# A change to a kernel

A Trainium2 kernel in Tile. Each change is traced through the code before it is run; then its result is given, and at the end why.

## The inputs

From the reference program:

~~~python
kernel_name = 'mk_gnn_preln_d4_gnn_r16_9c8155'
~~~

The reference program's inputs, by name, type and shape:

~~~text
x: float32 [3125, 64]
src: int32 [100000]
dst: int32 [100000]
edge_attr_64: float32 [100000, 64]
L0_gnn_W: float32 [8, 64, 64]
L0_gnn_a: float32 [8, 128, 1]
L0_gnn_merge_kernel: float32 [512, 64]
L1_gnn_w1_l: float32 [64, 64]
L1_gnn_b1: float32 [64]
L1_gnn_w1_r: float32 [64, 64]
L1_gnn_w2_l: float32 [64, 64]
L1_gnn_b2: float32 [64]
L1_gnn_w2_r: float32 [64, 64]
L2_gnn_W: float32 [64, 128]
L2_gnn_b: float32 [64]
L3_gnn_W_att: float32 [64, 512]
L3_gnn_att_src: float32 [8, 64]
L3_gnn_att_dst: float32 [8, 64]
L3_gnn_bias_att: float32 [64]
L3_gnn_W1: float32 [64, 128]
L3_gnn_b1: float32 [128]
L3_gnn_W2: float32 [128, 64]
L3_gnn_b2: float32 [64]
L3_gnn_ln1_g: float32 [64]
L3_gnn_ln1_b: float32 [64]
L3_gnn_ln2_g: float32 [64]
L3_gnn_ln2_b: float32 [64]
~~~

## The kernel

This version passes the check below. Parts that the changes do not touch are left out, as marked.

~~~python
from contextlib import ExitStack, contextmanager
import concourse.bass as bass
import concourse.tile as tile
from concourse import mybir
F32 = mybir.dt.float32
BF = mybir.dt.bfloat16
F8 = mybir.dt.float8e4
I16 = mybir.dt.int16
I32 = mybir.dt.int32
AF = mybir.ActivationFunctionType
ALU = mybir.AluOpType
AX = mybir.AxisListType
PSUM = bass.MemoryType.PSUM
DRAM = bass.MemoryType.DRAM
N, E, D, H = 3125, 100000, 64, 8
P = 128
NB = 25
# ... lines 18 to 28 left out
class Nodes:
# ... lines 30 to 32 left out
    def scope(self, bufs=2):
        with self.tc.tile_pool(name="n_work", bufs=1) as self.work, \
                self.tc.tile_pool(name="n_psum", bufs=bufs, space=PSUM) as self.psum:
            yield
    def basics(self):
# ... lines 38 to 40 left out
        self.ident = pool.tile([P, P], F32, name="ident")
# ... lines 42 to 44 left out
    def load_inputs(self):
# ... lines 46 to 54 left out
        asd = self.work.tile([H, 2 * D], F32, name="asd")
# ... lines 56 to 60 left out
    def load_weights(self):
        nc, w, pool = self.nc, self.w, self.pool
        W0, a0, M0, W3, asd, L2 = self.raw
# ... lines 64 to 68 left out
        self.V0d = pool.tile([P, H, D], F32, name="v0d")
        self.U0 = pool.tile([D, 2 * H], F32, name="u0")
        self.U3 = pool.tile([D, 2 * H], F32, name="u3")
        def heads(Wt, av, U, V):
# ... lines 73 to 80 left out
            WT = self.work.tile([D, H, D], F32, name="WT")
# ... lines 82 to 132 left out
    def ln(self, out, X, relu=False, g=None, b=None):
        nc = self.nc
        s = self.work.tile([P, NB], F32, name="ln_s")
        nc.vector.tensor_reduce(s, X, axis=AX.X, op=ALU.add)
# ... lines 137 to 142 left out
        nc.scalar.activation(v, v, AF.Sqrt, bias=self.eps, scale=1.0 / D)
# ... lines 144 to 171 left out
    def scores(self, h, U, name):
        hT = self.transposed(h, D, "hT")
        asd = self.pool.tile([P, NB, 2 * H], F32, name=name)
        self.linear([(hT, U)], 2 * H, lambda b0, b1, p: self.nc.vector.tensor_copy(asd[:, b0:b1, :], p))
        return asd
    def sage(self, out, A, S, bias, relu, resid=None):
# ... lines 178 to 199 left out
    def ffn(self, X, h, ao, pool=None):
# ... lines 201 to 218 left out
class General:
    def __init__(self, tc, nodes, ins, out, ctx):
        self.tc, self.nc, self.nd, self.ins, self.out = tc, tc.nc, nodes, ins, out
        nc = self.nc
        self.pool = ctx.enter_context(tc.tile_pool(name="g_pool", bufs=1))
        self.work = ctx.enter_context(tc.tile_pool(name="g_work", bufs=2))
        self.dr = ctx.enter_context(tc.tile_pool(name="g_dram", bufs=1, space=DRAM))
        self.psum = ctx.enter_context(tc.tile_pool(name="g_psum", bufs=1, space=PSUM))
# ... lines 227 to 245 left out
    def aggregate(self, tab, gkey, okey, att, width, done):
        nc, tc, work = self.nc, self.tc, self.work
        nc.gpsimd.iota(self.iob, pattern=[[1, P]], base=0, channel_multiplier=0,
                       allow_small_or_imprecise_dtypes=True)
        with tc.For_i(0, NP, P) as b:
# ... lines 251 to 253 left out
            with tc.For_i(0, NT, TJ) as t:
# ... lines 255 to 263 left out
                for j in range(TJ):
# ... lines 265 to 268 left out
                    if att == "outer":
                        m = work.tile([P, 2, 260], F32, name="g_m")
                        for s in range(2):
# ... lines 272 to 277 left out
                            nc.tensor.matmul(acc[s][:, :260], oh, m[:, s, :], start=False, stop=False,
                                             skip_group_check=True)
# ... lines 280 to 292 left out
        nc, work = self.nc, self.work
# ... lines 294 to 319 left out
        nc, work = self.nc, self.work
# ... lines 321 to 341 left out
    def run(self):
        nc, nd, dr, pool, work = self.nc, self.nd, self.dr, self.pool, self.work
        X = pool.tile([P, NB, D], F32, name="g_X")
        h = pool.tile([P, NB, D], F32, name="g_h")
        A = pool.tile([P, NB, P], F32, name="g_A")
        O = pool.tile([P, NB, D], F32, name="g_O")
# ... lines 348 to 354 left out
        nd.ln(h, X, relu=True)
# ... lines 356 to 359 left out
        def done0(b, acc):
            agg = work.tile([P, H, D], F32, name="g_agg")
            for s in range(2):
                den = work.tile([P, 4], F32, name="g_den")
# ... lines 364 to 379 left out
        nd.ln(h, X, relu=True)
# ... lines 381 to 387 left out
        for S, bias, last in ((nd.S1, "g1b1", False), (nd.S2, "g1b2", True)):
# ... lines 389 to 396 left out
        nd.ln(h, X, relu=True)
# ... lines 398 to 402 left out
        nd.ln(h, X, relu=True)
        to_dram(h)
        asd = nd.scores(h, nd.U3, "g_asd")
# ... lines 406 to 425 left out
        def done3(b, acc):
# ... lines 427 to 433 left out
            for s in range(2):
                v = agg[:, 4 * s:4 * s + 4, :]
                nc.vector.tensor_tensor(v, v, acc[s][:, :256].rearrange("p (h f) -> p h f", h=4), ALU.add)
                den = work.tile([P, 4], F32, name="g_den")
# ... lines 438 to 440 left out
                nc.vector.tensor_tensor(v, v, den[:, :, None].to_broadcast([P, 4, D]), ALU.mult)
# ... lines 442 to 445 left out
            nc.sync.dma_start(R[bass.ds(b, P), :], o)
        self.aggregate(T, "src", "dst", "outer", 260, done3)
        nc.sync.dma_start(O, rows(R))
        nd.ffn(X, h, O)
# ... lines 450 to 452 left out
WT = 5
CAP = WT * P
SLACK = 24
ELL = 72
NS = 3136
HALVES = ((0, 384, 768, 1152, 1536), (1536, 1920, 2304, 2688, NS))
F16 = mybir.dt.float16
class Fast:
    def __init__(self, tc, nodes, ins, out, pool, dbg=None):
        self.tc, self.nc, self.nd, self.ins, self.out, self.pool = tc, tc.nc, nodes, ins, out, pool
# ... lines 463 to 477 left out
    def consts(self):
# ... lines 479 to 481 left out
        self.identb = pool.tile([P, P], BF, name="identb")
        nc.vector.tensor_copy(self.identb, self.nd.ident)
        self.iotab = self.iota(pool, [P, P], BF, "iotab", [[1, P]])
# ... lines 485 to 488 left out
        nc.vector.tensor_scalar(self.sel, s4, self.iop, None, ALU.is_equal)
    def first_edge(self, work, dn, nb):
# ... lines 491 to 493 left out
        for i in range(nb):
            nc.vector.tensor_scalar(scr, self.frow, dn[:, i:i + 1], None, ALU.is_lt, ALU.add,
                                    accum_out=cnt[:, i:i + 1])
# ... lines 497 to 501 left out
        for i in range(nb):
# ... lines 503 to 506 left out
            nc.vector.tensor_scalar(scr[:, :P], gf, dn[:, i:i + 1], None, ALU.is_lt, ALU.add,
                                    accum_out=r[:, i:i + 1])
        nc.vector.scalar_tensor_tensor(r, k, float(P), r, ALU.mult, ALU.add)
        return r
    def setup(self, work, psum):
# ... lines 512 to 530 left out
        ones = work.tile([P, P], F32, name="ones")
        nc.vector.memset(ones, 1.0)
        pr = psum.tile([P, 2, P], F32, name="cb")
        for i in range(2):
            dg = work.tile([P, P], F32, name="dg", bufs=2)
            nc.vector.tensor_scalar(dg, self.nd.ident, rw[:, i:i + 1], None, ALU.mult)
            nc.tensor.matmul(pr[:, i, :], ones, dg, start=True, stop=True)
# ... lines 538 to 540 left out
        nc.vector.tensor_scalar(p5, self.iop, float(WT), None, ALU.mult)
# ... lines 542 to 545 left out
        nc.vector.tensor_scalar(dif, dif, float(CAP), None, ALU.is_gt, ALU.max, accum_out=self.flag())
# ... lines 547 to 553 left out
    def late_setup(self, work, pool):
# ... lines 555 to 565 left out
        nc.sync.dma_start(di, self.ins["dst"])
# ... lines 567 to 572 left out
        nc.vector.tensor_scalar(bad, self.lrel, 31.0, None, ALU.is_gt, ALU.max, accum_out=self.flag())
# ... lines 574 to 576 left out
        nc.vector.tensor_scalar(bad, self.drel, 0.0, None, ALU.is_lt, ALU.max, accum_out=self.flag())
        nc.vector.tensor_scalar(bad, self.drel, 63.0, None, ALU.is_gt, ALU.max, accum_out=self.flag())
# ... lines 579 to 581 left out
        db = work.tile([112, 7, P], BF, name="db")
# ... lines 583 to 603 left out
    def count_fetch(self, b):
        nw = P // CW
        ed = self.cw.tile([P, nw, WT, 2], F32, name="ed", bufs=3)
        for i in range(nw):
            self.gather(ed[:, i].rearrange("p a b -> p (a b)"), self.lkD,
                        self.widx[:, b * nw + i:b * nw + i + 1])
        return ed
    def count_window(self, ed, key, st, i):
# ... lines 612 to 620 stand in the diff
            nc.tensor.matmul(pc.rearrange("p d h -> p (d h)"), ol[:, k, :], ky, start=k == 0, stop=k == WT - 1)
        nc.scalar.copy(st[:, :, i * CW:(i + 1) * CW], pc.rearrange("p d h -> p h d"))
    def count_post(self, b, st):
        nc = self.nc
        for k, h0 in enumerate(range(0, NB, 8)):
            n = min(8, NB - h0)
            pt = self.cpsum.tile([P, 8, P], BF, name="tr")
            for q in range(n):
                nc.tensor.transpose(pt[:, q, :], st[:, h0 + q, :], self.identb)
            m = min(n * P, NS - h0 * P)
            nc.scalar.activation(self.CT[:, b, h0 * P:h0 * P + m], pt.rearrange("p a b -> p (a b)")[:, :m],
                                 AF.Copy, saturate=False)
# ... lines 633 to 640 stand in the diff
    def clip_lists(self, asd, pool, work, psum):
        nc = self.nc
        s2 = work.tile([P, 2, 2 * H], F32, name="cl_s")
        sq = work.tile([P, NB, 2 * H], F32, name="ab0")
        nc.scalar.activation(sq, asd, AF.Square)
        for i, t in enumerate((asd, sq)):
# ... lines 647 to 662 left out
        nc.vector.reciprocal(g, g)
# ... lines 664 to 674 left out
        nc.vector.tensor_tensor(sq, asd, thr[:, None, :].to_broadcast([P, NB, 2 * H]), ALU.is_gt)
# ... lines 676 to 691 left out
        rank = work.tile([P, 2, 8], F32, name="cl_r")
# ... lines 693 to 705 left out
        for i in range(2):
            oh = work.tile([P, 8, P], F32, name="cl_oh")
            nc.vector.tensor_tensor(oh, self.iota32w[:, None, :].to_broadcast([P, 8, P]),
                                    rank[:, i, :, None].to_broadcast([P, 8, P]), ALU.is_equal)
# ... lines 710 to 733 left out
        nc.vector.tensor_tensor(self.clsel, self.iota32w[:, None, :H].to_broadcast([P, 2, H]),
                                kf[:, :, None].to_broadcast([P, 2, H]), ALU.is_equal)
# ... lines 736 to 744 left out
    def clip_sums(self, h, work, psum):
        nc = self.nc
        CG = 5 * P
        cD = self.cw.tile([P, NB, P], F8, name="s8", bufs=1).rearrange("p h d -> p (h d)")[:, :NS]
# ... lines 749 to 754 left out
        yield
# ... lines 756 to 763 left out
        nc.scalar.activation(nF, as_, AF.Exp, scale=0.8)
        nc.scalar.activation(RS, as_, AF.Exp, scale=-0.2, bias=two)
        nc.scalar.activation(nB, ad_, AF.Exp)
        nc.vector.tensor_scalar(nF, nF, -1.0, None, ALU.mult)
        nc.vector.tensor_scalar(nB, nB, -1.0, None, ALU.mult)
        tab = self.asTD.rearrange("k (g c) -> (k g) c", c=CG)
# ... lines 770 to 781 stand in the diff
            for k in range(2):
                lo, hi = max(g * CG, HALVES[k][0]), min((g + 1) * CG, HALVES[k][-1])
                if lo < hi:
                    nc.vector.scalar_tensor_tensor(u[k][:, lo - HALVES[k][0]:hi - HALVES[k][0]],
                                                   F[:, lo - g * CG:hi - g * CG], 0.0, cD[:, lo:hi],
                                                   ALU.min, ALU.mult)
            yield
        cS = self.cw.tile([P, NB, P], F8, name="s8", bufs=1)
        cv = self.CD.rearrange("b p (h d) -> (b p h) d", d=P).bitcast(I32)
        for b in range(NB):
            self.gather(cS[:, b, :].bitcast(I32), cv, self.clcnt[:, b:b + 1])
        yield
# ... lines 794 to 807 stand in the diff
                    nc.tensor.transpose(pt[:, k, :], E[:, b0 + k, :], self.nd.ident)
                nc.scalar.copy(vT[:, b0:b0 + n, :], pt[:, :n, :])
            for k in range(5):
                b = 5 * g + k
                nc.tensor.matmul(pc[:, :D], vT[:, k, :], h[:, b, :], start=b == 0, stop=b == NB - 1,
                                 skip_group_check=True)
                nc.tensor.matmul(pc[:, D:D + 1], vT[:, k, :], self.ones32[:, :1], start=False, stop=b == NB - 1,
                                 skip_group_check=True)
            yield
        cs = work.tile([P, D + 1], F32, name="cl_cs", bufs=1)
        nc.vector.tensor_copy(cs, pc[:, :D + 1])
        self.cls = work.tile([P, 3, D + 1], BF, name="cl_c3", bufs=1)
        for k in range(3):
            nc.vector.tensor_copy(self.cls[:, k, :], cs)
            if k < 2:
                nc.vector.tensor_tensor(cs, cs, self.cls[:, k, :], ALU.subtract)
        self.cloh = work.tile([P, NS], BF, name="cl_oh", bufs=1)
        for c in range(0, NS, 512):
            n = min(512, NS - c)
            nf = work.tile([P, 1], F32, name="cl_nf2", bufs=1)
            nc.vector.tensor_scalar(nf, self.clnf[:, 0:1], float(-c), None, ALU.add)
            nc.vector.tensor_scalar(self.cloh[:, c:c + n], self.iota16[:, :n], nf, None, ALU.is_equal)
        yield
# ... lines 831 to 844 stand in the diff
        with ExitStack() as ctx:
            small = ctx.enter_context(tc.tile_pool(name="l0_small", bufs=1))
            self.CT = small.tile([P, NB, NS], F8, name="CT")
            asd = small.tile([P, NB, 2 * H], F32, name="asd0")
# ... lines 849 to 854 stand in the diff
            self.cpsum = psum
            self.cw = ctx.enter_context(tc.tile_pool(name="c_work", bufs=1))
            self.mult = self.cw.tile([P, NB], F32, name="mult")
            nw = P // CW
            with nd.scope():
                nd.load_inputs()
                with tc.tile_pool(name="s_work", bufs=1) as sw:
# ... lines 862 to 866 left out
                nd.linear([(hT, nd.U0)], 2 * H, lambda b0, b1, p: nc.vector.tensor_copy(asd[:, b0:b1, :], p))
                for c in range(0, NP, 512):
# ... lines 869 to 872 left out
                    nc.scalar.copy(asT[:, :n], p[:, :n])
                    nc.sync.dma_start(self.asTD[:, c:c + n], asT[:, :n])
                nc.sync.dma_start(rows(self.asdD), asd)
                nc.sync.dma_start(rows(self.hD), h)
                a_d = asd[:, :, H:]
                ab = nd.work.tile([P, NB, 2 * H], F32, name="ab0")
                nc.scalar.activation(ab, asd, AF.Abs)
# ... lines 880 to 896 stand in the diff
                AR[u] = work.tile([P, 1600], F32, name="ar")
                n = cuts[-1] - cuts[0]
                nc.sync.dma_start(AR[u][:, :n], self.asTD[hd:hd + 1, cuts[0]:cuts[-1]].to_broadcast([P, n]))
            def width(u, i):
                cuts = HALVES[u % 2]
                return cuts[i] - cuts[0], cuts[i + 1] - cuts[i], (i % 2) * D
            def weigh(u, b):
                hd, hf = divmod(u, 2)
# ... lines 905 to 913 stand in the diff
                    else:
                        nc.gpsimd.tensor_tensor(WA[u], WA[u], w[:, KD:], ALU.add)
                return w
            def gain(u, b, w):
                n = HALVES[u % 2][-1] - HALVES[u % 2][0]
                if b == 0:
                    ACC[u] = [acc.tile([P, 512], F32, name=nm) for nm in ("num0", "num1", "den")]
                num, den = ACC[u][:2], ACC[u][2]
                last = b == NB - 1
                for i in range(4):
# ... lines 924 to 950 stand in the diff
                    f(i, slice(0, P), slice(0, 384))
                if m1 > 384:
# ... lines 953 to 1013 stand in the diff
                    f = psum.tile([P, 8, D], F32, name=nm)
# ... lines 1015 to 1028 stand in the diff
                    if b + 2 < NB:
                        eds[b + 2] = self.count_fetch(b + 2)
                    ed = eds.pop(b)
                    key = self.cw.tile([P, nw, WT], F32, name="key", bufs=2)
                    nc.vector.scalar_tensor_tensor(key, ed[:, :, :, 1], float(NB * P * b),
                                                   self.woff.to_broadcast([P, nw, WT]), ALU.subtract, ALU.subtract)
                    st[b] = self.cw.tile([P, NB, P], BF, name="st", bufs=2)
                if 0 <= b - 1 < NB:
                    post[b - 1] = self.count_post(b - 1, st.pop(b - 1))
                for i in range(nw):
                    if b < NB:
                        self.count_window(ed, key, st[b], i)
# ... lines 1041 to 1054 left out
            if "CT" in self.dbg:
                nc.sync.dma_start(self.dbg["CT"], self.CT.rearrange("p b s -> p (b s)"))
            CL = {}
# ... lines 1058 to 1060 left out
            for u in range(2 * H):
                hd, hf = divmod(u, 2)
                if u >= 2:
                    for b in range(NB):
# ... lines 1065 to 1067 left out
                        if clip is not None:
                            if next(clip, self) is self:
                                clip = None
                                for k in range(2):
                                    CL[k] = self.clip_head(k, work)
                            continue
                        if fin is None and todo:
                            fin = finish(todo.pop(0))
                        if fin is not None and b % 2 and next(fin, self) is self:
# ... lines 1077 to 1092 stand in the diff
        r = pool.tile([P, NB, D], F32, name=name + "_r")
        nc.vector.memset(xp[:, :, 3 * D:], 1.0)
        nc.scalar.copy(xp[:, :, :D], h)
        nc.vector.tensor_tensor(r, h, xp[:, :, :D], ALU.subtract)
        nc.scalar.copy(xp[:, :, D:2 * D], r)
        nc.vector.tensor_tensor(r, r, xp[:, :, D:2 * D], ALU.subtract)
        nc.scalar.copy(xp[:, :, 2 * D:3 * D], r)
        return xp
    def layer1(self, X, h, late):
        tc, nc, nd = self.tc, self.nc, self.nd
        with ExitStack() as ctx:
# ... lines 1104 to 1116 left out
            for last, (S, bias) in enumerate(((nd.S1, "g1b1"), (nd.S2, "g1b2"))):
                xp = self.parts(pool, h, "xp")
                nc.gpsimd.tensor_copy(A[:, :, D:], h)
                for b0 in range(0, NB, 2):
                    m = min(2, NB - b0)
                    if b0 == 8 and not last:
                        with tc.tile_pool(name="ls_work", bufs=1) as lw:
# ... lines 1124 to 1130 left out
                    if not last:
                        nc.vector.tensor_copy(self.deg[:, b0:b0 + m], pv[:, :, 3 * D])
                        nc.vector.tensor_scalar(self.rdeg[:, b0:b0 + m], pv[:, :, 3 * D], 1.0, None, ALU.max)
                        nc.vector.reciprocal(self.rdeg[:, b0:b0 + m], self.rdeg[:, b0:b0 + m])
                    t = work.tile([P, 2, D], F32, name="l1t")[:, :m, :]
                    nc.scalar.copy(t, pv[:, :, 2 * D:3 * D])
# ... lines 1137 to 1140 left out
                if last:
                    nd.sage(X, A, S, bias, False, resid=X)
                else:
                    nd.sage(h, A, S, bias, True)
    def layer2(self, X, h):
        tc, nc, nd = self.tc, self.nc, self.nd
        G = 4 * K
        HC = 1600
        with ExitStack() as ctx:
# ... lines 1150 to 1155 left out
            nc.scalar.copy(xq[:, :, :D], h)
            r = pool.tile([P, NB, D], F32, name="xq_r")
            nc.vector.tensor_tensor(r, h, xq[:, :, :D], ALU.subtract)
            nc.scalar.activation(xq[:, :, D:], r, AF.Copy, scale=2048.0)
            sblk = self.iota(pool, [P, NB], F32, "sblk", [[P, NB]], mult=1)
            zb = pool.tile([P, 512], BF, name="zb")
            nc.vector.memset(zb, 0.0)
            hn = pool.tile([D, 2 * HC], F32, name="hn")
            with tc.tile_pool(name="l2_psum", bufs=1, space=PSUM) as psum, \
                    tc.tile_pool(name="l2_work", bufs=4) as work:
                acc = psum.tile([P, 4, 512], F32, name="l2acc")
                for i in range(4):
                    nc.tensor.matmul(acc[:, i, :], zb[:, :P], zb, start=True, stop=False, skip_group_check=True)
                def add(msg, oh, c0, lo, hi):
                    while lo < hi:
                        c = c0 + lo
                        half, q = divmod(c, HC)
                        n = min(hi - lo, HC - q, 512 - q % 512)
                        nc.tensor.matmul(acc[half * D:half * D + D, q // 512, q % 512:q % 512 + n], msg,
                                         oh[:, lo:lo + n], start=False, stop=False, skip_group_check=True)
                        lo += n
                for g in range(NT // G):
# ... lines 1178 to 1181 left out
                    if g in self.l2pe:
# ... lines 1183 to 1185 left out
                        for b in range(NB):
                            so = work.tile([P, G * P], F16, name="l2so", bufs=3)
                            nc.vector.tensor_scalar(so, sr, sblk[:, b:b + 1], None, ALU.is_equal)
                            for i in range(G):
                                nc.tensor.matmul(pg[:, i, :], so[:, i * P:(i + 1) * P], xq[:, b, :],
                                                 start=b == 0 and i % 4 == 0, stop=b == NB - 1,
                                                 skip_group_check=True)
                        nc.scalar.copy(gt, pg[:, :, :D])
# ... lines 1194 to 1201 left out
                    nc.vector.tensor_tensor(oh, self.iota32[:, None, :].to_broadcast([P, G, D]),
                                            self.drel[:, g * G:(g + 1) * G, None].to_broadcast([P, G, D]),
                                            ALU.is_equal)
                    for i in range(G):
                        add(mt[:, i, :], oh[:, i, :], CW * ((g * G + i) // K), 0, D)
                for half in range(2):
                    for i in range(4):
                        n = min(512, HC - i * 512)
                        nc.scalar.copy(hn[:, half * HC + i * 512:half * HC + i * 512 + n],
# ... lines 1211 to 1231 left out
    def layer3(self, X, h):
        tc, nc, nd = self.tc, self.nc, self.nd
        F = D + H
# ... lines 1235 to 1237 left out
        with ExitStack() as ctx:
            pool = ctx.enter_context(tc.tile_pool(name="l3_pool", bufs=1))
            T = self.dr.tile([NP, F], F32, name="T3")
            t3 = pool.tile([P, NB, F], F32, name="t3")
            asd = pool.tile([P, NB, 2 * H], F32, name="asd3")
            with nd.scope():
                nd.ln(h, X, relu=True)
                hT = nd.transposed(h, D, "hT")
                nd.linear([(hT, nd.U3)], 2 * H, lambda b0, b1, p: nc.vector.tensor_copy(asd[:, b0:b1, :], p))
            nc.scalar.copy(t3[:, :, :D], h)
            nc.vector.tensor_copy(t3[:, :, D:], asd[:, :, :H])
# ... lines 1249 to 1254 left out
            for b in range(NB):
# ... lines 1256 to 1258 left out
                AE.append(t)
# ... lines 1260 to 1273 left out
            RT = pool.tile([P, 104, 3 * 2 * H], BF, name="RT")
# ... lines 1275 to 1277 left out
            zb = pool.tile([P, 260], BF, name="zb3")
            nc.vector.memset(zb, 0.0)
            acc = [psum.tile([P, 512], F32, name=f"l3acc{i}") for i in range(2)]
            for a in acc:
                nc.tensor.matmul(a[:, :260], zb[:, :P], zb, start=True, stop=False, skip_group_check=True)
            GT, EL, AG = {}, {}, {}
            def fetch(g):
                gt = work.tile([P, G, F], F32, name="l3g", bufs=9)
# ... lines 1286 to 1289 left out
                nc.scalar.copy(sc, gt[:, :, D:])
# ... lines 1291 to 1299 left out
            def maxima(b):
                el = EL.pop(b)
# ... lines 1302 to 1307 left out
                nc.vector.tensor_tensor(m[:, 1, :], m[:, 1, :], asd[:, b, :H], ALU.max)
                nc.vector.tensor_tensor(m[:, 1, :], m[:, 1, :], asd[:, b, H:], ALU.add)
                nc.vector.scalar_tensor_tensor(m[:, 1, :], m[:, 1, :], 0.2, m[:, 1, :], ALU.mult, ALU.max)
                nc.vector.tensor_copy(m[:, 0, :], asd[:, b, H:])
                sa = selfa[:, b, :]
                nc.vector.tensor_tensor(sa, asd[:, b, :H], asd[:, b, H:], ALU.add)
                nc.vector.scalar_tensor_tensor(sa, sa, 0.2, sa, ALU.mult, ALU.max)
                nc.vector.tensor_tensor(sa, sa, m[:, 1, :], ALU.subtract)
                nc.scalar.activation(sa, sa, AF.Exp)
                mb = work.tile([P, 3, 2 * H], BF, name="mb3")
# ... lines 1318 to 1323 left out
                for q in range(4):
                    lo, hi = max(0, 4 * b + q - 2), 4 * b + q + 2
                    rs = slice(32 * q, 32 * q + 32)
                    nc.scalar.copy(RT[rs, lo:hi, :], mbf[rs, None, :].to_broadcast([32, hi - lo, 6 * H]))
            def retire(k):
# ... lines 1329 to 1331 left out
                for s in range(2):
                    nc.scalar.copy(AG[b][q:q + 32, s, :], acc[s][q:q + 32, :260])
                    nc.tensor.matmul(acc[s][q:q + 32, :260], zb[:, :32], zb, start=True, stop=False,
                                     skip_group_check=True)
                if k % 4 == 3:
                    finish(b)
            def finish(b):
                ag = AG.pop(b)
                sl = work.tile([P, 2, 260], F32, name="sl", bufs=1)
                rd = work.tile([P, 2, 4], F32, name="rd3")
                for k in range(H):
                    s, q = divmod(k, 4)
                    nc.scalar.activation(sl[:, s, q * D:(q + 1) * D], h[:, b, :], AF.Copy,
                                         scale=selfa[:, b, k:k + 1])
                nc.scalar.copy(sl[:, :, 256:], selfa[:, b, :].rearrange("p (s q) -> p s q", s=2))
                nc.vector.tensor_tensor(ag, ag, sl, ALU.add)
                nc.vector.tensor_scalar(rd, ag[:, :, 256:], 1e-16, None, ALU.add)
                nc.vector.reciprocal(rd, rd)
                av = work.tile([P, H, D], F32, name="av", bufs=1)
                for k in range(H):
                    s, q = divmod(k, 4)
                    nc.scalar.activation(av[:, k, :], ag[:, s, q * D:(q + 1) * D], AF.Copy,
                                         scale=rd[:, s, q:q + 1])
                pt = psum.tile([P, 4, P], F32, name="l3pt")
                ak = av.rearrange("p (k hh) f -> p k (hh f)", hh=2)
                for k in range(4):
                    nc.tensor.transpose(pt[:, k, :], ak[:, k, :], nd.ident)
                aT = work.tile([P, 4, P], F32, name="aT3", bufs=1)
                nc.scalar.copy(aT, pt)
# ... lines 1361 to 1365 left out
            def attend(g):
                gt = GT.pop(g).rearrange("p (i j) f -> p i j f", j=K)
                dr_ = work.tile([P, G * P], BF, name="drow", bufs=3)
                nc.sync.dma_start(dr_, self.dmodD[:, g * G * P:(g + 1) * G * P].to_broadcast([P, G * P]))
                ot = work.tile([P, G, P], BF, name="ot3")
                nc.vector.tensor_scalar(ot.rearrange("p t e -> p (t e)"), dr_, self.iop, None, ALU.is_equal)
# ... lines 1372 to 1383 left out
                nc.vector.tensor_tensor(
                    oh.rearrange("p i j l -> p (i j) l"), self.iota32[:, None, :32].to_broadcast([P, G, 32]),
                    self.lrel[:, g * G:(g + 1) * G, None].to_broadcast([P, G, 32]), ALU.is_equal)
                o2 = work.tile([P, P], F32, name="o23")
                nc.vector.tensor_scalar(o2, self.iota16[:, :P], self.row2[:, g:g + 1], None, ALU.is_equal)
                l1 = [psum.tile([P, 512], F32, name=f"l3one{s}", bufs=2) for s in range(2)]
                for j in range(K):
                    pr = work.tile([P, GC, 2, 260], F32, name="prod", bufs=4)
                    nc.scalar.activation(pr[:, :, :, 256:],
                                         z[:, :, j, :].rearrange("p i (s h) -> p i s h", s=2), AF.Exp)
# ... lines 1394 to 1404 left out
                for s in range(2):
                    sm = work.tile([P, 260], F32, name="sum3")
                    nc.scalar.copy(sm, l1[s][:, :260])
                    nc.tensor.matmul(acc[s][:, :260], o2, sm, start=False, stop=False, skip_group_check=True)
# ... lines 1409 to 1418 left out
                    done_b += 1
                while done_g < NG and done_g < g and min(NB - 1, (64 * done_g + 87) // P) < done_b:
                    attend(done_g)
                    done_g += 1
            while retired[0] < 4 * NB:
                retire(retired[0])
# ... lines 1425 to 1431 stand in the diff
            dr = self.dr
            self.CD = dr.tile([NB, P, NB * P], F8, name="CD")
            self.CTD = dr.tile([NP, NS], F8, name="CTD")
            self.asTD = dr.tile([2 * H, NP], F32, name="asTD")
            self.asdD = dr.tile([NP, 2 * H], F32, name="asdD")
            self.hD = dr.tile([NP, D], F32, name="hD")
            self.dmodD = dr.tile([1, EP], BF, name="dmodD")
            self.srcD = dr.tile([1, EP], I16, name="srcD")
            self.lkD = dr.tile([EP + 1024, 2], F32, name="lkD")
            X = pool.tile([P, NB, D], F32, name="X")
# ... lines 1442 to 1452 left out
            with tc.tile_pool(name="late", bufs=1) as late:
# ... lines 1454 to 1462 left out
def build(tc, ins, out, dbg=None):
    nc = tc.nc
    with tc.tile_pool(name="n_pool", bufs=1) as pool:
        nd = Nodes(tc, ins, pool)
        fired = pool.tile([1, 1], I32, name="fired")
        with tc.tile_pool(name="f_pool", bufs=1) as fp:
            fast = Fast(tc, nd, ins, out, fp, dbg)
            fast.run()
            with tc.tile_pool(name="fl_psum", bufs=1, space=PSUM) as ps:
# ... lines 1472 to 1493 left out
def layout(inputs):
# ... lines 1495 to 1497 left out
    pad = np.arange(EP - E)
    src = np.concatenate([np.asarray(inputs["src"]), (N + pad % (NP - 1 - N)).astype(np.int32)])
    dst = np.concatenate([np.asarray(inputs["dst"]), (N + pad // 32).astype(np.int32)])
    tail = np.full(1024, 2 * NP, np.int32)
    a["src"] = np.ascontiguousarray(src.reshape(CH, P, K).transpose(1, 0, 2).reshape(P, NT))
    a["dst"] = np.ascontiguousarray(dst.reshape(CH, P, K).transpose(1, 0, 2).reshape(P, NT))
    a["dcjp"] = np.ascontiguousarray(a["dst"].T)
    a["scjp"] = np.ascontiguousarray(a["src"].T)
    a["dnat"] = dst.reshape(NT, P)
    a["dfirst"] = np.ascontiguousarray(dst[::P]).reshape(1, NT)
    a["sd"] = np.ascontiguousarray(np.stack([np.concatenate([src, tail]), np.concatenate([dst, tail])], 1))
    a["e"] = np.concatenate([np.asarray(inputs["edge_attr_64"]), np.zeros((EP - E, D), np.float32)])
# ... lines 1510 to 1523 left out
~~~

## The check

Each version is built for the chip and then run in the instruction-level simulator with its race detector on. The run must end, and the outputs must be finite and agree with the reference within bounds. A version can fail by a data race, a semaphore race, a deadlock, NaN or inf, wrong values, a read of memory that it has not written, or a refusal by the build. The simulator fills memory that was never written with NaN and refuses most reads of bytes that still belong to an earlier tile. Tile gives a tile its slot at its first write; tiles of one tag take their slots in the order in which the code first writes them, while other ready work may be reordered; a deadlock over slots is found when the kernel is built.

## Change 1, to the kernel above

~~~diff
--- before.py
+++ after.py
@@ -612,9 +612,8 @@
         nc, work = self.nc, self.cw
         pc = self.cpsum.tile([P, CW, NB], F32, name="cb")
         ol = work.tile([P, WT, P], BF, name="ol", bufs=3)
-        eng = nc.gpsimd if i in self.opool else nc.vector
-        eng.tensor_tensor(ol, self.iotab[:, None, :].to_broadcast([P, WT, P]),
-                          ed[:, i, :, 0:1].to_broadcast([P, WT, P]), ALU.is_equal)
+        nc.vector.tensor_tensor(ol, self.iotab[:, None, :].to_broadcast([P, WT, P]),
+                                ed[:, i, :, 0:1].to_broadcast([P, WT, P]), ALU.is_equal)
         for k in range(WT):
             ky = work.tile([P, CW * NB], BF, name="ky", bufs=5)
             nc.vector.tensor_scalar(ky, self.iota16[:, :CW * NB], key[:, i, k:k + 1], None, ALU.is_equal)
@@ -633,8 +632,9 @@
             yield
             if k == 0:
                 s8 = self.cw.tile([P, NB, P], F8, name="s8", bufs=1).rearrange("p h d -> p (h d)")
-                nc.vector.tensor_scalar(s8, st.rearrange("p h d -> p (h d)"), 0.0, None, ALU.max, ALU.max,
-                                        accum_out=self.mult[:, b:b + 1], saturate=False)
+                sv = st.rearrange("p h d -> p (h d)")
+                nc.scalar.activation(s8, sv, AF.Copy, saturate=False)
+                nc.vector.tensor_scalar(sv, sv, 0.0, None, ALU.max, ALU.max, accum_out=self.mult[:, b:b + 1])
                 nc.sync.dma_start(self.CD[b], s8)
             yield
         nc.sync.dma_start(self.CTD[b * P:(b + 1) * P, :], self.CT[:, b, :])
@@ -770,12 +770,12 @@
         u = [self.cw.tile([P, 1600], F32, name="st", bufs=2) for _ in range(2)]
         self.clu = u
         def scores(i, g):
-            r = work.tile([P, CG], F32, name="w", bufs=4)
+            r = work.tile([P, CG], F32, name="cl_r", bufs=3)
             self.gather(r, tab, self.clrow[:, i, g:g + 1])
             return r
         for g in range(5):
             r = scores(1, g)
-            F = work.tile([P, CG], F32, name="w", bufs=4)
+            F = work.tile([P, CG], F32, name="cl_r", bufs=3)
             nc.scalar.activation(F, r, AF.Exp, scale=0.8)
             nc.scalar.activation(r, r, AF.Exp, scale=-0.2, bias=two)
             nc.vector.scalar_tensor_tensor(F, F, nB, r, ALU.mult, ALU.add)
@@ -794,14 +794,14 @@
         pc = psum.tile([P, 512], F32, name="cb")
         for g in range(5):
             r = scores(0, g)
-            E = work.tile([P, 5, P], F32, name="w", bufs=4)
+            E = work.tile([P, 5, P], F32, name="cl_r", bufs=3)
             Ef = E.rearrange("p b d -> p (b d)")
             nc.scalar.activation(Ef, r, AF.Exp)
             nc.vector.scalar_tensor_tensor(Ef, r, thr, Ef, ALU.is_le, ALU.mult)
             nc.vector.tensor_scalar(Ef, Ef, nF, RS, ALU.mult, ALU.add)
             nc.vector.scalar_tensor_tensor(E, E, 0.0, cS[:, 5 * g:5 * g + 5, :], ALU.min, ALU.mult)
             yield
-            vT = work.tile([P, 5, P], F32, name="w", bufs=4)
+            vT = work.tile([P, 5, P], F32, name="cl_r", bufs=3)
             for b0, n in ((0, 4), (4, 1)):
                 pt = psum.tile([P, 4, P], F32, name="tr")
                 for k in range(n):
@@ -831,14 +831,14 @@
     def clip_head(self, hd, work):
         nc = self.nc
         cx = work.tile([P, D], F32, name="cl_hx")
-        c1 = work.tile([P, D], F32, name="cl_h1")
+        c1 = work.tile([P, 32], F32, name="cl_h1")
         sx = work.tile([P, 3, D], BF, name="cl_hs")
-        s1 = work.tile([P, 3, D], BF, name="cl_ht")
+        s1 = work.tile([P, 3, 32], BF, name="cl_ht")
         d, s = self.clsel[:, 1, hd:hd + 1], self.clsel[:, 0, hd:hd + 1]
         nc.vector.tensor_scalar(cx, self.clx, d, None, ALU.mult)
-        nc.vector.tensor_copy(c1, d.to_broadcast([P, D]))
+        nc.vector.tensor_copy(c1, d.to_broadcast([P, 32]))
         nc.vector.tensor_scalar(sx, self.cls[:, :, :D], s, None, ALU.mult)
-        nc.vector.tensor_scalar(s1, self.cls[:, :, D:].to_broadcast([P, 3, D]), s, None, ALU.mult)
+        nc.vector.tensor_scalar(s1, self.cls[:, :, D:].to_broadcast([P, 3, 32]), s, None, ALU.mult)
         return (cx, sx), (c1, s1)
     def layer0(self, X, h):
         tc, nc, nd = self.tc, self.nc, self.nd
@@ -849,6 +849,8 @@
             Bd = small.tile([P, NB, H], F32, name="Bd")
             ones = self.ones32 = small.tile([P, D], F32, name="ones32")
             nc.vector.memset(ones, 1.0)
+            ad8 = small.tile([P, NB], F32, name="ad8")
+            ad2 = small.tile([P, NB], F32, name="ad2")
             tiny = small.tile([P, 1], F32, name="tiny")
             nc.vector.memset(tiny, 1e-30)
             psum = ctx.enter_context(tc.tile_pool(name="l0_psum", bufs=1, space=PSUM))
@@ -880,17 +882,28 @@
                 f = self.flag()
                 nc.vector.tensor_reduce(f, ab, axis=AX.XY, op=ALU.max)
                 nc.vector.tensor_scalar(f, f, 3.0, None, ALU.is_gt)
+                nc.vector.tensor_scalar(ad8, asd[:, :, H], 0.8, None, ALU.mult)
+                nc.vector.tensor_scalar(ad2, asd[:, :, H], 0.2, None, ALU.mult)
                 self.clip_lists(asd, small, nd.work, nd.psum)
                 nc.scalar.activation(Bd, a_d, AF.Exp, scale=0.2)
             acc = ctx.enter_context(tc.tile_pool(name="l0_acc", bufs=2, space=PSUM))
             work = ctx.enter_context(tc.tile_pool(name="l0_work", bufs=2))
-            OT = work.tile([P, 2, 2, 448], F32, name="OT", bufs=1)
+            OT = X.rearrange("p b f -> p (b f)")
             nc.gpsimd.memset(OT, 0.0)
+            OT = [OT[:, :384], OT[:, 384:768], OT[:, 768:1152], OT[:, 1152:]]
             selb = work.tile([P, 4, D], F32, name="selb", bufs=1)
             nc.vector.tensor_copy(selb, self.sel[:, :, None].to_broadcast([P, 4, D]))
-            O = X
             AR, ACC, WA = {}, {}, {}
-            KD, KT = 6 * P, 6 * P // 4
+            KD = 6 * P
+            def rows4(u):
+                n = HALVES[u % 2][-1] - HALVES[u % 2][0]
+                t = [(j, 0, 192 * j, 192) for j in range(4)]
+                c = KD
+                for j in range(4):
+                    m = 192 if n == 1536 or j < 2 else 224
+                    t.append((j, 192, c, m))
+                    c += m
+                return t
             def load_row(u):
                 hd, hf = divmod(u, 2)
                 cuts = HALVES[hf]
@@ -905,9 +918,14 @@
                 s0, s1 = HALVES[hf][0], HALVES[hf][-1]
                 n = s1 - s0
                 w = work.tile([P, 1600], F32, name="w", bufs=4)[:, :n]
-                nc.scalar.activation(w, AR[u][:, :n], AF.Exp, bias=asd[:, b, H + hd:H + hd + 1], scale=0.8)
-                nc.vector.scalar_tensor_tensor(w, w, Bd[:, b, hd:hd + 1], self.CT[:, b, s0:s1], ALU.max, ALU.mult)
-                if u >= 2:
+                c = self.CT[:, b, s0:s1]
+                if u < 2:
+                    nc.scalar.activation(w, AR[u][:, :n], AF.Relu, bias=ad8[:, b:b + 1], scale=0.8)
+                    nc.scalar.activation(w, w, AF.Exp, bias=ad2[:, b:b + 1])
+                    nc.gpsimd.tensor_tensor(w, w, c, ALU.mult)
+                else:
+                    nc.scalar.activation(w, AR[u][:, :n], AF.Exp, bias=asd[:, b, H + hd:H + hd + 1], scale=0.8)
+                    nc.vector.scalar_tensor_tensor(w, w, Bd[:, b, hd:hd + 1], c, ALU.max, ALU.mult)
                     if b == 0:
                         WA[u] = work.tile([P, 1600 - KD], F32, name="wa")[:, :n - KD]
                         nc.gpsimd.tensor_copy(WA[u], w[:, KD:])
@@ -924,27 +942,32 @@
                     c0, m, q = width(u, i)
                     nc.tensor.matmul(num[i // 2][q:q + D, :m], h[:, b, :], w[:, c0:c0 + m],
                                      start=b == 0, stop=last and u < 2, skip_group_check=True)
-                for i in range(4):
-                    if u < 2:
-                        c0, m, _ = width(u, i)
-                    else:
-                        c0, m = i * KT, KT
-                    nc.tensor.matmul(den[32 * i:32 * i + 32, :m], ones[:, :32], w[:, c0:c0 + m],
-                                     start=b == 0, stop=last)
-            def clipped(u, dst, part, start, stop):
-                cx, sx = CL[u // 2][part]
+                for j, q, c0, m in rows4(u)[:8 if u < 2 else 4]:
+                    nc.tensor.matmul(den[32 * j:32 * j + 32, q:q + m], ones[:, :32], w[:, c0:c0 + m],
+                                     start=b == 0 and q == 0, stop=last and u < 2, skip_group_check=True)
+            def clipped(u, dst, start):
+                cx, sx = CL[u // 2][0]
                 s0 = HALVES[u % 2][0]
                 for i in range(4):
                     c0, m, q = width(u, i)
-                    o = dst[i // 2][q:q + D, :m]
-                    nc.tensor.matmul(o, cx, self.clu[u % 2][:, c0:c0 + m], start=start, stop=False,
-                                     skip_group_check=True)
+                    nc.tensor.matmul(dst[i // 2][q:q + D, :m], cx, self.clu[u % 2][:, c0:c0 + m], start=start,
+                                     stop=False, skip_group_check=True)
                 for k in range(3):
                     for i in range(4):
                         c0, m, q = width(u, i)
-                        o = dst[i // 2][q:q + D, :m]
-                        nc.tensor.matmul(o, sx[:, k, :], self.cloh[:, s0 + c0:s0 + c0 + m], start=False,
-                                         stop=stop and k == 2, skip_group_check=True)
+                        nc.tensor.matmul(dst[i // 2][q:q + D, :m], sx[:, k, :], self.cloh[:, s0 + c0:s0 + c0 + m],
+                                         start=False, stop=k == 2, skip_group_check=True)
+            def clipped1(u, den, start):
+                c1, s1 = CL[u // 2][1]
+                s0 = HALVES[u % 2][0]
+                for j, q, c0, m in rows4(u):
+                    nc.tensor.matmul(den[32 * j:32 * j + 32, q:q + m], c1, self.clu[u % 2][:, c0:c0 + m],
+                                     start=start and q == 0, stop=False, skip_group_check=True)
+                for k in range(3):
+                    for j, q, c0, m in rows4(u):
+                        nc.tensor.matmul(den[32 * j:32 * j + 32, q:q + m], s1[:, k, :],
+                                         self.cloh[:, s0 + c0:s0 + c0 + m], start=False, stop=k == 2,
+                                         skip_group_check=True)
             def both(u, f):
                 m1 = width(u, 3)[1]
                 for i in range(2):
@@ -953,61 +976,58 @@
                     f(1, slice(D, P), slice(384, m1))
             def evacuate(u):
                 num, den = ACC[u][:2], ACC[u][2]
-                first = u < 2
-                nd_ = f"ds{u}" if first else "ds"
-                dw_ = 448 if first else KT
-                ds = work.tile([P, dw_], F32, name=nd_, bufs=1)
-                if first:
-                    for i in range(4):
-                        m = width(u, i)[1]
-                        nc.scalar.copy(ds[32 * i:32 * i + 32, :m], den[32 * i:32 * i + 32, :m])
-                        if m < 448:
-                            nc.vector.memset(ds[32 * i:32 * i + 32, m:], 0.0)
-                else:
-                    nc.scalar.copy(ds, den[:, :KT])
-                if first:
-                    ns = [work.tile([P, 448], F32, name=f"nr{u}{i}", bufs=1) for i in range(2)]
-                    both(u, lambda i, r, c: nc.scalar.copy(ns[i][r, c], num[i][r, c]))
-                    num = ns
-                ACC[u] = (num, ds)
+                ns = [work.tile([P, 448], F32, name=f"nr{u}{i}", bufs=1) for i in range(2)]
+                ds = work.tile([P, 416], F32, name=f"ds{u}", bufs=1)
+                both(u, lambda i, r, c: nc.scalar.copy(ns[i][r, c], num[i][r, c]))
+                rowsof(u, lambda r, c: nc.scalar.copy(ds[r, c], den[r, c]))
+                ACC[u] = ns + [ds]
+            def rowsof(u, f):
+                f(slice(0, P), slice(0, 384))
+                if u % 2:
+                    f(slice(D, P), slice(384, 416))
             def finish(u):
                 hd, hf = divmod(u, 2)
-                num, ds = ACC.pop(u)
+                *num, den = ACC.pop(u)
+                rd = work.tile([P, 416], F32, name="rd", bufs=1)
+                nc.vector.memset(rd[:D, 384:], 0.0)
                 if u < 2:
                     f = [psum.tile([P, 512], F32, name=nm) for nm in ("tr", "cb")]
-                    clipped(u, f, 0, True, True)
+                    clipped(u, f, True)
                     both(u, lambda i, r, c: nc.vector.tensor_tensor(num[i][r, c], num[i][r, c], f[i][r, c], ALU.add))
                     yield
+                    t = psum.tile([P, 512], F32, name="tr")
+                    clipped1(u, t, True)
+                    rowsof(u, lambda r, c: nc.vector.tensor_tensor(rd[r, c], den[r, c], t[r, c], ALU.add))
+                    rowsof(u, lambda r, c: nc.vector.tensor_scalar(rd[r, c], rd[r, c], 1e-30, None, ALU.max))
+                else:
+                    clipped1(u, den, False)
+                    wa = WA.pop(u)
+                    for j, q, c0, m in rows4(u)[4:]:
+                        nc.tensor.matmul(den[32 * j:32 * j + 32, q:q + m], ones[:, :32], wa[:, c0 - KD:c0 - KD + m],
+                                         start=False, stop=True, skip_group_check=True)
+                    rowsof(u, lambda r, c: nc.scalar.activation(rd[r, c], den[r, c], AF.Identity, bias=tiny[r]))
+                yield
+                rowsof(u, lambda r, c: nc.vector.reciprocal(rd[r, c], rd[r, c]))
+                yield
                 f = [psum.tile([P, 512], F32, name=nm) for nm in ("tr", "cb")]
-                clipped(u, f, 1, True, False)
-                if u < 2:
-                    for i in range(4):
-                        _, m, q = width(u, i)
-                        nc.tensor.matmul(f[i // 2][q:q + D, :m], selb[:, i, :], ds[:, :m], start=False, stop=True,
-                                         skip_group_check=True)
-                else:
-                    for j in range(4):
-                        q = j // 2 * D
-                        nc.tensor.matmul(f[0][q:q + D, j % 2 * KT:j % 2 * KT + KT], selb[:, j, :], ds,
-                                         start=False, stop=True, skip_group_check=True)
-                    wa = WA.pop(u)
-                    for i in (2, 3):
-                        c0, m, q = width(u, i)
-                        nc.tensor.matmul(f[1][q:q + D, :m], ones, wa[:, c0 - KD:c0 - KD + m], start=False, stop=True,
-                                         skip_group_check=True)
-                rd = [work.tile([P, 448], F32, name=f"rd{i}", bufs=1) for i in range(2)]
-                both(u, lambda i, r, c: nc.scalar.activation(rd[i][r, c], f[i][r, c], AF.Identity, bias=tiny[r]))
+                for j, q, c0, m in rows4(u):
+                    i = q > 0
+                    d = j // 2 * D
+                    o = j % 2 * 192 if m == 192 else j % 2 * 224
+                    nc.tensor.matmul(f[i][d:d + D, o:o + m], selb[:, j, :], rd[:, q:q + m], start=True, stop=True)
+                rn = [work.tile([P, 448], F32, name=f"rn{i}", bufs=1) for i in range(2)]
+                both(u, lambda i, r, c: nc.scalar.copy(rn[i][r, c], f[i][r, c]))
                 yield
-                both(u, lambda i, r, c: nc.vector.reciprocal(rd[i][r, c], rd[i][r, c]))
-                both(u, lambda i, r, c: nc.vector.tensor_tensor(rd[i][r, c], num[i][r, c], rd[i][r, c], ALU.mult))
+                both(u, lambda i, r, c: nc.vector.tensor_tensor(rn[i][r, c], num[i][r, c], rn[i][r, c], ALU.mult))
                 yield
                 f = [psum.tile([P, 512], F32, name=nm) for nm in ("tr", "cb")]
                 for i in range(4):
                     _, m, q = width(u, i)
-                    nc.tensor.matmul(f[i // 2][q:q + D, :m], nd.V0d[q:q + D, hd, :], rd[i // 2][q:q + D, :m],
+                    nc.tensor.matmul(f[i // 2][q:q + D, :m], nd.V0d[q:q + D, hd, :], rn[i // 2][q:q + D, :m],
                                      start=True, stop=True)
                 yield
-                both(u, lambda i, r, c: nc.vector.tensor_tensor(OT[r, hf, i, c], OT[r, hf, i, c], f[i][r, c], ALU.add))
+                both(u, lambda i, r, c: nc.vector.tensor_tensor(OT[2 * hf + i][r, c], OT[2 * hf + i][r, c], f[i][r, c],
+                                                                ALU.add))
             def close(hf):
                 ov = O[:, 12 * hf:12 * hf + 12, :].rearrange("p (i q k) f -> p i q k f", q=2, k=3)
                 for q, nm in enumerate(("tr", "cb")):
@@ -1015,14 +1035,13 @@
                     rs = slice(q * D, q * D + D)
                     for i in range(2):
                         for k in range(3):
-                            nc.tensor.transpose(f[:, 3 * i + k, :], OT[rs, hf, i, k * P:k * P + P], nd.ident[rs, rs])
+                            nc.tensor.transpose(f[:, 3 * i + k, :], OT[2 * hf + i][rs, k * P:k * P + P], nd.ident[rs, rs])
                     nc.vector.tensor_copy(ov[:, :, q], f[:, :6, :].rearrange("p (i k) f -> p i k f", k=3))
                     if hf and q:
-                        nc.tensor.transpose(f[:D, 6, :], OT[rs, 1, 1, 384:448], nd.ident[rs, rs])
+                        nc.tensor.transpose(f[:D, 6, :], OT[3][rs, 384:448], nd.ident[rs, rs])
                         nc.vector.tensor_copy(O[:D, NB - 1, :], f[:D, 6, :])
             for u in range(2):
                 load_row(u)
-            nc.vector.memset(O[64:, NB - 1, :], 0.0)
             st, post, W = {}, {}, {}
             for b in range(NB + 2):
                 if b < NB:
@@ -1077,16 +1096,19 @@
                             fin = None
                     if hf and hd + 1 < H:
                         CL[hd + 1] = self.clip_head(hd + 1, work)
-                    clipped(u, ACC[u][:2], 0, False, True)
-                evacuate(u)
+                    clipped(u, ACC[u][:2], False)
+                else:
+                    evacuate(u)
                 if u == 0:
                     load_row(2)
                 todo.append(u)
+            O = work.tile([P, NB, D], F32, name="w", bufs=4)
+            nc.vector.memset(O[D:, NB - 1, :], 0.0)
             close(0)
             for _ in finish(todo.pop()):
                 pass
             close(1)
-            nc.vector.scalar_tensor_tensor(O, O, 0.2, O, ALU.mult, ALU.max)
+            nc.vector.scalar_tensor_tensor(X, O, 0.2, O, ALU.mult, ALU.max)
     def parts(self, pool, h, name):
         nc = self.nc
         xp = pool.tile([P, NB, 3 * D + 1], BF, name=name)
@@ -1425,7 +1447,6 @@
                 retired[0] += 1
     def run(self):
         tc, nc, nd, pool = self.tc, self.nc, self.nd, self.pool
-        self.opool = ()
         self.l2pe = set(range(1, 49, 3))
         self.dr = tc.tile_pool(name="f_dram", bufs=1, space=DRAM)
         with self.dr as self.dr:
~~~

### Trace

1. Hunks in order.
 - `count_window`: the one-hot `ol` is always built on VectorE.
 - `count_post`: `s8` comes from a ScalarE Copy, and VectorE rewrites `sv` in place with `accum_out` into `mult`.
 - `clip_sums`: tag "w" (bufs=4) becomes "cl_r" (bufs=3, [P,640] F32).
 - `clip_head`: `c1` and `s1` shrink to 32 columns.
 - `layer0` setup: `ad8` and `ad2` are new; `OT` is a list of views of `X`; `rows4` is new.
 - `weigh`: u < 2 uses Relu, Exp and a GpSimd multiply.
 - `gain`, `clipped`, `clipped1`: den layout is 4 quadrants by up to 416 columns.
 - `evacuate`/`finish`: den of u >= 2 stays in PSUM, `rd` is inverted first and then spread into `rn`.
 - `close` and tail: `O` is a "w" tile, and `X` is written last. `opool` is dropped.

2. `count_post`. `s8` reads `sv` before the in-place `max(x, 0)`. Counts are non-negative, so the rewrite leaves the same bytes for the later transposes of `st`. `self.mult[:, b:b + 1]` still gets the row maximum. Tile orders ScalarE read, VectorE write and PE reads. The form `AF.Copy, saturate=False` already appears a few lines earlier. Closed.

3. Weights for u < 2. Relu gives max(0, 0.8·as + 0.8·ad). Exp with bias 0.2·ad gives max(exp(0.8·as + ad), exp(0.2·ad)), which is what the old Exp and `Bd` maximum gave. `asd[:, :, H]` is head 0, and u = 0, 1 are both head 0. `ad8` and `ad2` are written before the count loop. GpSimd multiplies SBUF `w` by SBUF `CT`, so no PSUM operand is involved.

4. "cl_r" slots. Can three buffers lock? First loop: r, F, r', F'; each r is last read in forming its own F, and each F by the `u[k]` products of its own g. Second loop: r, E, vT. r is last read before vT is written, and the next r needs only the old r's release. Releasing an earlier tile needs at most the next tile of the tag (r needs F or E, E needs vT), and three slots hold both. The "cl_r" of `clip_lists` is drawn from `nd.work`, passed there as its work pool.

5. `rows4` by hand. u even, n = 1536: columns 0, 192, 384, 576 at q = 0; then 768, 960, 1152, 1344 at q = 192, ending at 1536. u odd, n = 1600: the second four have m = 192, 192, 224, 224, at 768, 960, 1152, 1376, ending at 1600. The widest bank column is 192 + 224 = 416, below 512. `WA` has n − 768 columns, 832 for odd u, and the last slice is 608:832.

6. Written bits of den. At b = 0, q = 0 each j issues `start=True` in its own quadrant; the q = 192 matmul follows with `start=False`. The Trainium skill's PSUM page says `first_mm` clears the bank's bits on the quadrants written, and a matmul without it overwrites where bits are clear. So for u < 2 the second region begins by overwriting. For u >= 2 only the first four run in `gain`; `clipped1(u, den, False)` finds the q = 192 bits still clear, overwrites, then adds the three `s1` terms, and `wa` adds the weights. The q = 0 region accumulates. In `t`, q = 0 starts all four quadrants before any q = 192 write. Closed.

7. Is anything in `rd` read unwritten? Even u: `rowsof` writes 0:384 and every selb slice ends at 384. Odd u: j = 2, 3 read `rd[:, 192:416]` over all 128 partitions. Partitions 64:128 of 384:416 come from the second range in `rowsof`, and 0:64 from `nc.vector.memset(rd[:D, 384:], 0.0)`. The reciprocal skips that zero corner, so no 0·inf arises in the selb product. Empty denominators are floored or biased at 1e-30, whose reciprocal is finite in fp32.

8. Does the spread match `num`? Columns 0:384 go to `f[0][0:64]` at o = 0, 192; 384:768 to `f[0][64:128]`. At q = 192, 768:1152 goes to `f[1][0:64]`, and 1152 onward to `f[1][64:128]` at o = 0 and 192 or 224, ending at 448 for odd u. `width` places the numerator identically. Both matmuls of a quadrant use `start=True` on disjoint columns; the clear drops bits and not data, and neither accumulates. `sel`'s making is partly left out, but the old code used it on the same rows 32j.

9. Operands. `num` (PSUM) times `rn` (SBUF) has one PSUM input; `den` plus `t` for u < 2 is SBUF plus PSUM. PSUM banks: three acc tags by two, plus "tr" and "cb", is 8.

10. Does longer PSUM life of den and num close a cycle? `clip_sums` has 1 + 5 + 1 + 10 + 1 = 18 yields, so if it starts at b = 0 it takes 19 calls, leaving b = 19, 21, 23 in u = 2. `finish(0)` and `finish(1)` take 7 calls each, `finish(2)` takes 6. After u = 3 there were 3 + 12 = 15 calls, so `finish(2)` has made one. Its product with `num` is then written in code after `gain(4, 0)`, whose tiles want the slots of u = 2.

11. Test of that cycle. `gain(4, 0)` waits for `finish(2)` to read `num`. That read needs `rd`, `rn`, "tr", "cb" and `selb`; their earlier users are earlier finish steps. It needs no "w" tile, `wa`, or acc tile of u = 4. The PE, ACT and DVE work of `finish(2)` is ready and may be scheduled ahead. The cost is a stall. u = 4 offers 12 calls for 5 + 6, so later units catch up; `finish(14)` ends within u = 15, before `close(0)`. The CL slots of `c1` and `s1`, of two buffers, are released by the same finishes.

12. `OT` over `X`. The pieces are 384, 384, 384 and 448 columns, together 1600 = NB·D. The memset covers them before any add. `close` reads them by transpose into `O`; `O[D:, NB-1]` is zeroed, `O[:D, NB-1]` comes from `OT[3]`, and blocks 0 to 23 from the two closes. `X` is overwritten only afterwards, ordered by Tile. `O` is 6400 bytes, the size of a "w" slot, and `finish(15)` takes no "w". The old code already overwrote `X` here.

13. Space. Gains: cl_r 7680, rd 1664, ad8 and ad2 200. `rn` replaces the old rd pair. Losses: OT 7168, ds 256 and 768, `c1` and `s1` 640. The net is about +0.7 KiB; the total cannot be formed from the printed lines.

14. Weighing. The riskiest new access is the numerator read of `finish(2)` after `gain(4, 0)`, closed by its independence from every u = 4 tile in step 11. Unwritten `rd` is closed by its memset. What remains is the small space growth and the scheduler's ordering. The forecast is a pass.

Verdict before the run: it passes the check (chance of passing: 77 in 100).

### Result

The version passed the check.

## Why change 1 passed

A near version read memory that it had not written, or went out of bounds:

~~~text
RuntimeError: Attempt to read data for sbuf tensor rd_7742 (id: 1579) accessed memory that's partially uninitialized
~~~

From that version to this one:

~~~diff
--- before.py
+++ after.py
@@ -990,4 +990,5 @@
                 *num, den = ACC.pop(u)
                 rd = work.tile([P, 416], F32, name="rd", bufs=1)
+                nc.vector.memset(rd[:D, 384:], 0.0)
                 if u < 2:
                     f = [psum.tile([P, 512], F32, name=nm) for nm in ("tr", "cb")]
~~~

The easiest place to break is the denominator tile `rd` in `finish(u)`, first for u = 1. There `rowsof` writes `rd` at 0:384 on all 128 partitions, but 384:416 only on `slice(D, P)`.

For odd u, `rows4` gives j = 2 and 3 `m = 224` at q = 192. The matmul `selb[:, j, :], rd[:, q:q + m]` therefore reads 192:416 on all 128 partitions. Partitions 0 to 63 of 384:416 have no writer except `nc.vector.memset(rd[:D, 384:], 0.0)`. The `selb` rows cannot mask unwritten bytes here, since the read itself is refused, as the message shows. The reciprocal uses the same `rowsof` ranges, so it leaves the zero corner alone. For even u the slices end at 384.

The near version differs only by that memset, and its message names `rd_7742` as "partially uninitialized". The message names the tile but not the reading instruction; the selb matmul is the likely reader, since the reciprocal stays inside the written ranges. The deciding rule, that memory never written may as a rule not be read, comes from the checker's description and the message.

On a chip. No chip run of this version is shown, and a pass in the simulator leaves that open.

The trace in hindsight. Step 7 decided it: it found the corner, its matmul reader and the memset that writes it. Recounted: 18 yields in `clip_sums`, 7 and 6 calls per `finish`, a `rows4` end of 1600, and 9544 minus 8832 bytes, or 712, in step 13.

The pass settles the slot cycle of steps 10 and 11 and the space doubt of step 13 for this build. Step 8 rested on left-out lines for `sel`, steps 10 and 11 for the loop around `finish`, and step 13 for the total. The closing step ranked the `num` read as riskiest, while the near run shows the `rd` corner was the place that actually failed when unguarded.

To carry over. When a ragged tile is written by ranges and then fed whole to a matmul across all partitions, compare the widest read slice with the written ranges partition by partition, and find a writer for every leftover corner even where the other operand is zero.
